# A change to a kernel

A Trainium2 kernel in Tile for eight cores. Each change is traced through the code before it is run; then its result is given, and at the end why.

## The inputs

From the reference program:

~~~python
kernel_name = 'mk_xattn_seq_d1_seqx_r4_cb2151'
~~~

The reference program's inputs, by name, type and shape, before any split over the cores:

~~~text
x: bfloat16 [128, 128, 256]
ctx_1024: bfloat16 [128, 128, 256]
L0_xattn_ln1_g: bfloat16 [256]
L0_xattn_ln1_b: bfloat16 [256]
L0_xattn_ln2_g: bfloat16 [256]
L0_xattn_ln2_b: bfloat16 [256]
L0_xattn_ln3_g: bfloat16 [256]
L0_xattn_ln3_b: bfloat16 [256]
L0_xattn_a1_wq: bfloat16 [256, 256]
L0_xattn_a1_wk: bfloat16 [256, 256]
L0_xattn_a1_wv: bfloat16 [256, 256]
L0_xattn_a1_wo: bfloat16 [256, 256]
L0_xattn_a1_bo: bfloat16 [256]
L0_xattn_a2_wq: bfloat16 [256, 256]
L0_xattn_a2_wk: bfloat16 [256, 256]
L0_xattn_a2_wv: bfloat16 [256, 256]
L0_xattn_a2_wo: bfloat16 [256, 256]
L0_xattn_a2_bo: bfloat16 [256]
L0_xattn_ff_w1: bfloat16 [256, 2048]
L0_xattn_ff_b1: bfloat16 [2048]
L0_xattn_ff_w2: bfloat16 [1024, 256]
L0_xattn_ff_b2: bfloat16 [256]
L0_xattn_d_q1: bfloat16 [1]
L0_xattn_d_k1: bfloat16 [1]
L0_xattn_d_v1: bfloat16 [1]
L0_xattn_d_w1: bfloat16 [1]
L0_xattn_d_q2: bfloat16 [1]
L0_xattn_d_k2: bfloat16 [1]
L0_xattn_d_v2: bfloat16 [1]
L0_xattn_d_w2: bfloat16 [1]
~~~

## The kernel

This version passes the check below. Parts that the changes do not touch are left out, as marked.

~~~python
import numpy as np
import concourse.bass as bass
import concourse.tile as tile
from concourse import mybir
from concourse.masks import make_identity
DT = mybir.dt
A = mybir.AluOpType
AF = mybir.ActivationFunctionType
F32, BF, F16, I8, I16, I32 = DT.float32, DT.bfloat16, DT.float16, DT.int8, DT.int16, DT.int32
NB = 16
NG = 4
D = 256
FF = 1024
KS = 4096.0
EPS = 1e-5
def input_shard_spec():
    return {}
def general_path(nc, tc, fb, ps, x_all, c_all, out, W, vec, bo, dl, rdl, odv, par, epst, ident):
    out_r = out[:, :, :].rearrange("b p d -> (b p) d")
    def ptile(nm, dt=F32, n=512):
        return ps.tile([128, n], dt, name=nm, bufs=2)
    sc, rdw = [], []
    for a in range(2):
        s_ = fb.tile([128, 1], F32, name=f"fs{a}")
        nc.vector.tensor_scalar(out=s_[:], in0=dl[:, 4 * a:4 * a + 1], scalar1=dl[:, 4 * a + 1:4 * a + 2], scalar2=0.25,
                                op0=A.mult, op1=A.mult)
        sc.append(s_)
    vz = fb.tile([128, 8, 48], BF, name="vz")
    nc.vector.memset(vz[:], 0.0)
    with tc.For_i(0, 128, 1) as b:
        rows = bass.ds(b * 128, 128)
        xb = fb.tile([128, D], BF, name="xb")
        nc.sync.dma_start(xb[:], x_all[rows, :])
        cb = fb.tile([128, D], BF, name="cb")
        nc.sync.dma_start(cb[:], c_all[rows, :])
        xf = fb.tile([128, D], F32, name="xf")
        nc.vector.tensor_copy(xf[:], xb[:])
        def tr(src, dst, gam=None, bet=None):
            tp = ptile("mm", BF, 1024)
            for k in range(2):
                nc.tensor.transpose(tp[:, k * 128:(k + 1) * 128], src[:, k * 128:(k + 1) * 128], ident[:])
            for k in range(2):
                if gam is None:
                    nc.vector.tensor_copy(dst[:, k, :], tp[:, k * 128:(k + 1) * 128])
                else:
                    nc.vector.tensor_scalar(out=dst[:, k, :], in0=tp[:, k * 128:(k + 1) * 128], scalar1=gam[:, k:k + 1],
                                            scalar2=bet[:, k:k + 1], op0=A.mult, op1=A.add)
        def ln(n, i):
            stt = fb.tile([128, 6], F32, name="fstt")
            nc.vector.bn_stats(out=stt[:], in_=xf[:])
            mv = fb.tile([128, 2], F32, name="fmv")
            nc.vector.bn_aggr(out=mv[:], in_=stt[:])
            lv = fb.tile([128, 1], F32, name="flv")
            nc.scalar.activation(lv[:], mv[:, 1:2], AF.Ln, bias=epst[:])
            rs = fb.tile([128, 1], F32, name="frs")
            nc.scalar.activation(rs[:], lv[:], AF.Exp, scale=-0.5)
            hn = fb.tile([128, D], BF, name="fhn")
            nc.vector.tensor_scalar(out=hn[:], in0=xf[:], scalar1=mv[:, 0:1], scalar2=rs[:], op0=A.subtract, op1=A.mult)
            hT = fb.tile([128, 2, 128], BF, name=f"fhT{n}")
            tr(hn[:], hT, vec[f"ln{n}_g"], vec[f"ln{n}_b"])
            nc.vector.tensor_tensor(out=xf[:], in0=xf[:], in1=bo[i][:], op=A.add)
            return hT
        cT = fb.tile([128, 2, 128], BF, name="fcT")
        tr(cb[:], cT)
        for a in range(2):
            hT = ln(a + 1, a)
            kvT = hT if a == 0 else cT
            def proj(w, src, rd):
                p = ptile("mm")
                for m in range(2):
                    for k in range(2):
                        nc.tensor.matmul(p[:, m * 128:(m + 1) * 128], lhsT=w[:, k, m * 128:(m + 1) * 128], rhs=src[:, k, :],
                                         start=(k == 0), stop=(k == 1))
                q8 = fb.tile([128, 2, 128], I8, name="fq8", bufs=2)
                nc.scalar.activation(q8[:], p[:, 0:256].rearrange("p (m n) -> p m n", m=2), AF.Identity, scale=rd)
                return q8
            q8 = proj(W[f"a{a + 1}_wq"], hT, rdl[:, 4 * a:4 * a + 1])
            qT = fb.tile([128, 2, 128], BF, name="fqT")
            nc.vector.tensor_copy(qT[:], q8[:])
            k8 = proj(W[f"a{a + 1}_wk"], kvT, rdl[:, 4 * a + 1:4 * a + 2])
            kT = []
            for pr in range(2):
                t = fb.tile([128, 2, 128], BF, name=f"fkT{pr}")
                nc.vector.tensor_scalar(out=t[:], in0=k8[:], scalar1=par[:, pr:pr + 1], scalar2=None, op0=A.mult)
                kT.append(t)
            p = ptile("mm")
            for k in range(2):
                nc.tensor.matmul(p[:, 0:256], lhsT=kvT[:, k, :], rhs=W[f"a{a + 1}_wv"][:, k, :], start=(k == 0), stop=(k == 1))
            v8 = fb.tile([128, 256], I8, name="fv8")
            nc.scalar.activation(v8[:], p[:, 0:256], AF.Identity, scale=rdl[:, 4 * a + 2:4 * a + 3])
            nc.vector.tensor_copy(vz[:].rearrange("p q (a c) -> p q a c", a=3)[:, :, 0:3:2, :],
                                  v8[:].rearrange("p (q a c) -> p q a c", a=2, c=16))
            sim = fb.tile([128, 16, 128], F32, name="fsim")
            for gq in range(4):
                S = ps.tile([128, 4, 128], F32, name="s0")
                for hh in range(4):
                    m, pr = hh // 2, hh % 2
                    nc.tensor.matmul(S[:, hh, :], lhsT=qT[32 * gq:32 * gq + 32, m, :], rhs=kT[pr][32 * gq:32 * gq + 32, m, :],
                                     start=True, stop=True)
                nc.vector.tensor_scalar(out=sim[:, 4 * gq:4 * gq + 4, :], in0=S[:], scalar1=sc[a][:], scalar2=None, op0=A.mult)
            red = fb.tile([128, 16], F32, name="fred", bufs=2)
            nc.vector.tensor_reduce(out=red[:], in_=sim[:], axis=mybir.AxisListType.X, op=A.max)
            nc.vector.tensor_tensor(out=sim[:], in0=sim[:], in1=red[:, :, None].to_broadcast([128, 16, 128]), op=A.subtract)
            nc.scalar.activation(sim[:], sim[:], AF.Exp)
            sm = fb.tile([128, 16], F32, name="fsm")
            nc.vector.tensor_reduce(out=sm[:], in_=sim[:], axis=mybir.AxisListType.X, op=A.add)
            ri = fb.tile([128, 16], F32, name="fri")
            nc.vector.reciprocal(ri[:], sm[:])
            nc.vector.tensor_tensor(out=sim[:], in0=sim[:], in1=ri[:, :, None].to_broadcast([128, 16, 128]), op=A.mult)
            pi_ = fb.tile([128, 16, 128], I32, name="fpi")
            nc.vector.tensor_scalar(out=pi_[:], in0=sim[:], scalar1=rdl[:, 4 * a + 3:4 * a + 4], scalar2=None, op0=A.mult)
            pq = fb.tile([128, 16, 128], BF, name="fpq")
            nc.vector.tensor_scalar(out=pq[:], in0=pi_[:], scalar1=0.0, scalar2=255.0, op0=A.max, op1=A.min)
            pp = fb.tile([128, 16, 128], BF, name="fpp")
            for hf in range(2):
                tp = ptile("mm", BF, 1024)
                for h in range(8):
                    nc.tensor.transpose(tp[:, h * 128:(h + 1) * 128], pq[:, hf * 8 + h, :], ident[:])
                nc.vector.tensor_copy(pp[:, hf * 8:hf * 8 + 8, :], tp[:].rearrange("p (h i) -> p h i", h=8))
            o = ps.tile([128, 2, 2, 128], F32, name="acc", bufs=2)
            for m in range(2):
                for pr in range(2):
                    for gq in range(4):
                        nc.tensor.matmul(o[32 * gq:32 * gq + 32, m, 0, :], lhsT=vz[:, m * 4 + gq, pr * 16:pr * 16 + 32],
                                         rhs=pp[:, 4 * gq + m * 2 + pr, :], start=(pr == 0), stop=(pr == 1), tile_position=(0, 32 * gq))
            oT = fb.tile([128, 2, 128], BF, name="foT")
# ... lines 127 to 132 left out
        u = fb.tile([128, 8, 128], BF, name="fu")
        for j in range(8):
# ... lines 135 to 139 left out
            ge = fb.tile([128, 128], BF, name="fge")
# ... lines 141 to 146 left out
        yb = fb.tile([128, D], BF, name="fyb")
        nc.vector.tensor_tensor(out=yb[:], in0=p[:, 0:256], in1=xf[:], op=A.add)
        nc.sync.dma_start(out_r[rows, :], yb[:])
LAT = 0.16
class Buf:
    __slots__ = ("tag", "users", "t")
    def __init__(self, tag):
        self.tag, self.users, self.t = tag, [], None
class Op:
    __slots__ = ("name", "alts", "deps", "prio", "alloc", "uses", "lat", "mode", "gate", "end", "eng", "start", "hook", "seq")
class Plan:
    def __init__(self, bufs):
        self.ops, self.bufs, self.slack = [], bufs, SLACK
        self.prog, self.window, self.stop = 0, WIN, 32
    def op(self, name, alts, deps=(), prio=0.0, alloc=(), uses=(), lat=0.0, mode=None, gate=None, hook=None):
        o = Op()
        o.name, o.alts, o.prio, o.lat, o.mode, o.gate, o.hook = name, alts, prio, lat, mode, gate, hook
        o.deps = [d for d in deps if d is not None]
        o.alloc, o.uses = list(alloc), list(uses)
        o.end = o.eng = o.start = None
        o.seq = len(self.ops)
        for b in o.alloc + o.uses:
            b.users.append(o)
        self.ops.append(o)
        return o
    def run(self):
        free, live = {}, {t: [] for t in self.bufs}
        todo, order, mode = list(self.ops), [], "E"
        while todo:
            cand = {}
            for o in todo:
                if self.prog < self.stop and o.prio > self.prog + self.window:
                    continue
                if any(d.end is None for d in o.deps) or (o.gate is not None and not o.gate()):
                    continue
                t0, ok = 0.0, True
                for b in o.alloc:
                    lv, n = live[b.tag], self.bufs[b.tag]
# ... lines 185 to 218 left out
        return order
def c_act(n, psum=True, ptr=0):
    return ((61 if psum else 112) + n + 112 * ptr) / 1200.0
def c_dve(n, mode=1, psum=False, ptr=0):
    return ((62 if psum else 66) + 58 * ptr + n / mode) / 960.0
def c_pe(cols, tiled=False):
    return cols / 1950.0 + (0.1 if tiled else 0.03)
def kernel(tc, ins, outs):
    nc = tc.nc
    P = "L0_xattn_"
    x_all = ins["x"][:, :, :].rearrange("b p d -> (b p) d")
    c_all = ins["ctx_1024"][:, :, :].rearrange("b p d -> (b p) d")
    out = outs[0]
    out_v = out[:, :, :].rearrange("(r b) p d -> p r b d", r=8)
    from contextlib import ExitStack
    with ExitStack() as st:
        cpool = st.enter_context(tc.tile_pool(name="cst", bufs=1))
        big = st.enter_context(tc.tile_pool(name="big", bufs=1))
        ek0 = st.enter_context(tc.tile_pool(name="ek0", bufs=1))
        wk = st.enter_context(tc.tile_pool(name="wk", bufs=2))
        fk = st.enter_context(tc.tile_pool(name="fk", bufs=2))
        at = st.enter_context(ExitStack())
        ak = at.enter_context(tc.tile_pool(name="ak", bufs=2))
        ps = st.enter_context(tc.tile_pool(name="ps", bufs=1, space=bass.MemoryType.PSUM))
        dr = st.enter_context(tc.tile_pool(name="dr", bufs=4, space=bass.MemoryType.DRAM))
        e0 = st.enter_context(ExitStack())
        BUFS = {"s0": 1, "s1": 1, "mm": 2, "acc": 2, "hn": 2, "hT": 4, "qT": 2, "kT0": 2, "kT1": 2, "cT": 2, "c_sb": 2,
                "q8": 4, "v8": 3, "e": 5, "rb": 4, "ti": 2, "pp": 3, "oT": 2, "u": 2, "ge": 3, "yo": 4, "ls": 2, "r": 2,
# ... lines 247 to 249 left out
        ACT, DVE, POOL, PE, SP, NIL = "ACT", "DVE", "POOL", "PE", "SP", "NIL"
        W, vec = {}, {}
        pid = nc.sync.partition_id()
        xr = big.tile([128, NB, D], F32, name="xr")
        vps = [big.tile([128, 4, 8, 48], BF, name=f"vp{i}") for i in range(BUFS["vp"])]
        nvp = [0]
        dl_b = cpool.tile([128, 8], BF, name="dl_b")
        dl = cpool.tile([128, 8], F32, name="dl")
        rdl = cpool.tile([128, 8], F32, name="rdl")
        ident = cpool.tile([128, 128], BF, name="ident")
        par = cpool.tile([128, 2], F32, name="par")
        kmask = [cpool.tile([128, 2], F32, name=f"km{a}") for a in range(2)]
        odv = [cpool.tile([128, 1], F32, name=f"od{a}") for a in range(2)]
        mhalf = cpool.tile([128, 4], F32, name="mhalf")
        epst = cpool.tile([128, 1], F32, name="epst")
        zero = cpool.tile([128, 1], F32, name="zero")
        oneh = cpool.tile([128, 8, 32], BF, name="oneh")
        gi = cpool.tile([1, 1], I32, name="gi")
        def load_delta(eng, i):
            nm = ("d_q1", "d_k1", "d_v1", "d_w1", "d_q2", "d_k2", "d_v2", "d_w2")[i]
            eng.dma_start(dl_b[:, i:i + 1], ins[P + nm][:].rearrange("(o k) -> o k", o=1).partition_broadcast(128))
        def conv_delta(a, lo, hi):
            nc.vector.tensor_copy(dl[:, lo:hi], dl_b[:, lo:hi])
            nc.vector.reciprocal(rdl[:, lo:hi], dl[:, lo:hi])
        def masks(a):
            cc = cpool.tile([128, 1], F32, name=f"cc{a}")
            nc.vector.tensor_tensor(out=cc[:], in0=dl[:, 4 * a:4 * a + 1], in1=dl[:, 4 * a + 1:4 * a + 2], op=A.mult)
            nc.vector.tensor_scalar(out=kmask[a][:], in0=par[:], scalar1=cc[:], scalar2=0.25 * KS, op0=A.mult, op1=A.mult)
        def mk_odv(a):
            nc.vector.tensor_tensor(out=odv[a][:], in0=dl[:, 4 * a + 2:4 * a + 3], in1=dl[:, 4 * a + 3:4 * a + 4], op=A.mult)
        def mk_guard():
            gv = cpool.tile([1, 4], F32, name="gv")
            for a in range(2):
                nc.vector.tensor_tensor(out=gv[:, a:a + 1], in0=dl[0:1, 4 * a:4 * a + 1], in1=dl[0:1, 4 * a + 1:4 * a + 2], op=A.mult)
                nc.vector.tensor_copy(gv[:, 2 + a:3 + a], dl[0:1, 4 * a + 3:4 * a + 4])
            gf = cpool.tile([1, 8], F32, name="gf")
            for k, (lo, lim, o_) in enumerate(((0, 36.0 / 65536.0, A.is_lt), (0, 1e-7, A.is_gt), (2, 1e-4, A.is_gt), (2, 1e3, A.is_lt))):
                nc.vector.tensor_scalar(out=gf[:, 2 * k:2 * k + 2], in0=gv[:, lo:lo + 2], scalar1=lim, scalar2=None, op0=o_)
            gs = cpool.tile([1, 1], F32, name="gs")
            nc.vector.tensor_reduce(out=gs[:], in_=gf[:], axis=mybir.AxisListType.X, op=A.add)
            nc.vector.tensor_copy(gi[:], gs[:])
        def setup_dve():
            nc.vector.memset(epst[:], EPS)
            nc.vector.memset(zero[:], 0.0)
            nc.vector.memset(mhalf[:], -0.5)
            for v in vps:
                nc.vector.memset(v[:, :, :, 16:32], 0.0)
        def setup_pool():
            make_identity(nc, ident[:])
            nc.gpsimd.memset(oneh[:], 0.0)
            for hh in range(8):
                nc.gpsimd.memset(oneh[:, hh, hh:hh + 1], 1.0)
            nc.gpsimd.memset(oneh[:, 0, 8:32], 1.0)
        pi = cpool.tile([128, 1], I32, name="pi")
        def setup_par():
            pa = cpool.tile([128, 1], I32, name="pa")
            nc.vector.tensor_scalar(out=pa[:], in0=pi[:], scalar1=16, scalar2=None, op0=A.bitwise_and)
            nc.vector.tensor_scalar(out=par[:, 1:2], in0=pa[:], scalar1=1.0 / 16, scalar2=None, op0=A.mult)
            nc.vector.tensor_scalar(out=par[:, 0:1], in0=par[:, 1:2], scalar1=-1.0, scalar2=1.0, op0=A.mult, op1=A.add)
        def load_vec(eng, nm, k):
            t = cpool.tile([128, k], BF, name="vb_" + nm)
            eng.dma_start(t[:], ins[P + nm][:].rearrange("(k p) -> p k", p=128))
            vec[nm] = (t, cpool.tile([128, k], F32, name="vf_" + nm))
        def cvt_vec(nm):
            t, f = vec[nm]
            nc.gpsimd.tensor_copy(f[:], t[:])
            vec[nm] = f
        def load_w(nm, k, n):
            t = W[nm] = cpool.tile([128, k, n], BF, name="w_" + nm)
            nc.sync.dma_start(t[:], ins[P + nm][:, :].rearrange("(k p) n -> p k n", p=128))
        bo = [cpool.tile([128, D], BF, name=f"bc{i}") for i in range(3)]
        def load_bc(i):
            nc.sync.dma_start(bo[i][:], ins[P + ("a1_bo", "a2_bo", "ff_b2")[i]][:].rearrange("(o k) -> o k", o=1).partition_broadcast(128))
        dma = lambda nm, fn, prio, kb, deps=(), **k: op(nm, [(SP, 0.45, fn)], deps, prio, lat=2.1 + kb / 330.0, **k)
        pool_ = lambda nm, fn, dur, prio, deps=(), **k: op(nm, [(POOL, dur, fn)], deps, prio, **k)
        dve_ = lambda nm, fn, dur, prio, deps=(), **k: op(nm, [(DVE, dur, fn)], deps, prio, **k)
        d_pid = op("pid", [(SP, 1.0, lambda: None)], prio=-99)
        o_tab = op("tab", [(ACT, 1.3, lambda: nc.scalar.preload_act_table_set("natural_log_exp_and_others"))], prio=-99)
        d_dl = [op(f"dl{i}", [(ACT, 0.4, lambda i=i: load_delta(nc.scalar, i))], prio=-98 + i, lat=2.2) for i in range(3)]
        x_g, x_op = {}, {}
        def load_x(g, ts):
            if g not in x_g:
                x_g[g] = big.tile([128, 4, D], BF, name="x_sb", bufs=BUFS["x_sb"])
            n = len(ts)
            nc.sync.dma_start(x_g[g][:, ts[0]:ts[0] + n, :],
                              x_all[bass.ds(pid * 2048 + g * 512 + ts[0] * 128, n * 128), :].rearrange("(t p) d -> p t d", p=128))
        for h in range(2):
            for t in (2 * h, 2 * h + 1):
                x_op[0, t] = None
            o = dma(f"x0{h}", lambda h=h: load_x(0, (2 * h, 2 * h + 1)), -90 + h, 128, [d_pid])
            x_op[0, 2 * h] = x_op[0, 2 * h + 1] = o
        w_op = {}
        def wload(nm, k, n, prio):
            w_op[nm] = dma(nm, lambda: load_w(nm, k, n), prio, k * n * 2 * 128 / 1024.0)
        for i, nm in enumerate(("a1_wq", "a1_wk", "a1_wv")):
            wload(nm, 2, D, -80 + i)
        for g in range(1, NG):
            o = dma(f"x{g}", lambda g=g: load_x(g, (0, 1, 2, 3)), -70 + 2 * g if g < 2 else 4 * g - 9, 256, [d_pid])
            for t in range(4):
                x_op[g, t] = o
        for i in range(3, 8):
            d_dl.append(dma(f"dl{i}", lambda i=i: load_delta(nc.sync, i), -60 + i, 1))
        o_iota = pool_("iota", lambda: nc.gpsimd.iota(pi[:], [[0, 1]], base=0, channel_multiplier=1), 0.2, -99)
        v_op = {}
# ... lines 354 to 356 left out
        for i, (nm, k) in enumerate((("ln2_g", 2), ("ln2_b", 2), ("ln3_g", 2), ("ln3_b", 2), ("ff_b1", 16))):
            o = dma(nm, lambda nm=nm, k=k: load_vec(nc.sync, nm, k), 2.0 + i, 30)
            v_op[nm] = pool_("cv" + nm, lambda nm=nm: cvt_vec(nm), 0.15, 4.0 + i, [o])
        bo_op = [dma(f"bo{i}", lambda i=i: load_bc(i), (-50, 3, 9)[i], 64) for i in range(3)]
        o_id = pool_("setup_pool", setup_pool, 1.2, -95)
        o_sd = dve_("setup_dve", setup_dve, 1.6, -99)
# ... lines 363 to 373 left out
        def tile_of(pool, L, key, buf, shape, dt):
            L[key] = pool.tile(shape, dt, name=buf, bufs=BUFS[buf])
        def layer_norm(i, g, prio, src_of, src_ops, parts=((0, 1, 2, 3),)):
            L = {}
# ... lines 378 to 384 left out
            for pi_, ts in enumerate(parts):
                n = len(ts)
                K = {}
                def stats(ts, K=K, n=n, first=True):
                    if first:
                        K["mv"] = wk.tile([128, n, 2], F32, name=f"mv{n}", bufs=6)
                    for t in ts:
                        stt = wk.tile([128, 6], F32, name="stt", bufs=4)
                        nc.vector.bn_stats(out=stt[:], in_=src_of(t))
                        nc.vector.bn_aggr(out=K["mv"][:, t - K["t0"], :], in_=stt[:])
                K["t0"] = ts[0]
                so, prev = [], None
                for c0 in range(0, n, 2):
                    prev = dve_(f"st{i}{g}{ts[c0]}", lambda tt=ts[c0:c0 + 2], f=(c0 == 0), stats=stats: stats(tt, first=f), 0.92, prio + 0.1,
                                [src_ops[t] for t in ts[c0:c0 + 2]] + [prev])
                    so.append(prev)
                def rstd_pool(K=K, n=n):
                    ve = wk.tile([128, n], F32, name="ve", bufs=4)
                    nc.gpsimd.tensor_scalar(out=ve[:], in0=K["mv"][:, :, 1], scalar1=EPS, scalar2=None, op0=A.add)
                    rs = K["rs"] = wk.tile([128, n], F32, name="rsp", bufs=6)
                    nc.gpsimd.tensor_tensor(out=rs[:], in0=ve[:], in1=mhalf[:, 0:n], op=A.pow)
                    nb = wk.tile([128, n], F32, name="nb", bufs=4)
                    nc.gpsimd.tensor_tensor(out=nb[:], in0=K["mv"][:, :, 0], in1=rs[:], op=A.mult)
                    K["nn"] = wk.tile([128, n], F32, name="nn", bufs=6)
                    nc.gpsimd.tensor_scalar(out=K["nn"][:], in0=nb[:], scalar1=-1.0, scalar2=None, op0=A.mult)
                def rstd_act(K=K, n=n):
                    lv = wk.tile([128, n], F32, name="lv", bufs=2)
                    nc.scalar.activation(lv[:], K["mv"][:, :, 1], AF.Ln, bias=epst[:])
                    K["rs"] = wk.tile([128, n], F32, name="rs", bufs=2)
                    nc.scalar.activation(K["rs"][:], lv[:], AF.Exp, scale=-0.5)
# ... lines 415 to 420 left out
                    def ap_pool(t=t, K=K):
                        k = t - K["t0"]
                        nc.gpsimd.tensor_scalar(out=L["hn"][:, t, :], in0=src_of(t), scalar1=K["rs"][:, k:k + 1],
                                                scalar2=K["nn"][:, k:k + 1], op0=A.mult, op1=A.add)
                    def ap_dve(t=t, K=K, fast=fast):
                        k = t - K["t0"]
                        if fast:
                            nc.vector.tensor_scalar(out=L["hn"][:, t, :], in0=src_of(t), scalar1=K["mv"][:, k, 0:1],
                                                    scalar2=K["rs"][:, k:k + 1], op0=A.subtract, op1=A.mult)
                        else:
                            nc.vector.tensor_scalar(out=L["hn"][:, t, :], in0=src_of(t), scalar1=K["rs"][:, k:k + 1],
                                                    scalar2=K["nn"][:, k:k + 1], op0=A.mult, op1=A.add)
# ... lines 433 to 437 left out
                T = {}
                def tr(ts=ts, T=T, n=n):
                    T["tp"] = ps.tile([128, 2, n * 128], BF, name="mm", bufs=BUFS["mm"])
                    for k in range(2):
                        for t in ts:
                            nc.tensor.transpose(T["tp"][:, k, (t - ts[0]) * 128:(t - ts[0] + 1) * 128], L["hn"][:, t, k * 128:(k + 1) * 128], ident[:])
                to = op(f"tr{i}{g}{pi_}", [(PE, c_pe(n * 256), tr)], [applied[t] for t in ts] + [o_id], prio + 0.5, alloc=[btp], uses=[bhn])
                evs = []
                for k in range(2):
                    def ev(eng, k=k, ts=ts, T=T, n=n):
                        gam, bet = vec[f"ln{i + 1}_g"][:, k:k + 1], vec[f"ln{i + 1}_b"][:, k:k + 1]
                        dst = L["hT"][:, k, ts[0] * 128:(ts[0] + n) * 128]
                        if eng == ACT:
                            nc.scalar.activation(dst, T["tp"][:, k, :], AF.Identity, scale=gam, bias=bet)
                        else:
                            nc.vector.tensor_scalar(out=dst, in0=T["tp"][:, k, :], scalar1=gam, scalar2=bet, op0=A.mult, op1=A.add)
                    evs.append(op(f"hT{i}{g}{pi_}{k}", [(DVE, c_dve(n * 128, 2, True, 2), lambda ev=ev: ev(DVE)),
                                                       (ACT, c_act(n * 128, True, 2), lambda ev=ev: ev(ACT), PEN[3])],
                                  [to, ahT, v_op[f"ln{i + 1}_g"], v_op[f"ln{i + 1}_b"]], prio + 0.6, uses=[btp, bhT]))
                for t in ts:
# ... lines 458 to 460 left out
                def ab(eng, t=t):
                    eng.tensor_tensor(out=xr[:, 4 * g + t, :], in0=src_of(t), in1=bo[i][:], op=A.add)
# ... lines 463 to 465 left out
        def proj(a, g, wn, L, key, bsrc, deps_of, m, prio, part, di):
            n, c0 = len(part) * 128, part[0] * 128
            bmm, bq = Buf("mm"), Buf("q8")
            T = {}
            def mm():
                T["p"] = ps.tile([128, 512], F32, name="mm", bufs=BUFS["mm"])
                for k in range(2):
                    nc.tensor.matmul(T["p"][:, :n], lhsT=W[wn][:, k, m * 128:(m + 1) * 128], rhs=L[key][:, k, c0:c0 + n],
                                     start=(k == 0), stop=(k == 1))
            def ev(eng):
                T["q8"] = ak.tile([128, 512], I8, name="q8", bufs=BUFS["q8"])
                rd = rdl[:, di:di + 1]
                if eng == ACT:
                    nc.scalar.activation(T["q8"][:, :n], T["p"][:, :n], AF.Identity, scale=rd)
                else:
                    nc.vector.tensor_scalar(out=T["q8"][:, :n], in0=T["p"][:, :n], scalar1=rd, scalar2=None, op0=A.mult)
            o = op(f"pj{wn}{g}{m}", [(PE, c_pe(2 * n), mm)], deps_of + [w_op[wn]], prio, alloc=[bmm], uses=[bsrc])
            e_ = op(f"pe{wn}{g}{m}", [(ACT, c_act(n, True, 1), lambda: ev(ACT)), (DVE, c_dve(n, 1, True, 1), lambda: ev(DVE), PEN[2])],
                    [o, o_cd if di < 3 else o_cd2], prio + 0.05, alloc=[bq], uses=[bmm])
            return T, e_, bq, n, c0
        units = []
        for a, g in ORDER:
# ... lines 488 to 491 left out
        def prep(a, g, prio):
# ... lines 493 to 506 left out
            else:
                kv, kvkey, kprio = {}, "cT", prio - 1.5
                bc, bkv, btp = Buf("c_sb"), Buf("cT"), Buf("mm")
                def lc():
                    kv["c"] = ak.tile([128, 4, D], BF, name="c_sb", bufs=BUFS["c_sb"])
                    nc.sync.dma_start(kv["c"][:], c_all[bass.ds(pid * 2048 + g * 512, 512), :].rearrange("(t p) d -> p t d", p=128))
                lo = dma(f"c{g}", lc, prio - 3, 256, [d_pid], alloc=[bc])
                def tr():
                    kv["tp"] = ps.tile([128, 2, 512], BF, name="mm", bufs=BUFS["mm"])
                    for k in range(2):
                        for t in range(4):
                            nc.tensor.transpose(kv["tp"][:, k, t * 128:(t + 1) * 128], kv["c"][:, t, k * 128:(k + 1) * 128], ident[:])
# ... lines 519 to 521 left out
                for k in range(2):
                    evs.append(op(f"cT{g}{k}", [(DVE, c_dve(512, 2, True), lambda k=k: nc.vector.tensor_copy(kv["cT"][:, k, :], kv["tp"][:, k, :])),
                                                (ACT, c_act(512), lambda k=k: nc.scalar.activation(kv["cT"][:, k, :], kv["tp"][:, k, :], AF.Copy))],
                                  [to, ca], kprio + 0.1, uses=[btp, bkv]))
                kvdone = {t: evs for t in range(4)}
            G = {}
            bqT, bk0, bk1, bvp = Buf("qT"), Buf("kT0"), Buf("kT1"), Buf("vp")
            def alloc():
                for nm, dt in (("qT", BF), ("kT0", F16), ("kT1", F16)):
                    G[nm] = ak.tile([128, 2, 512], dt, name=nm, bufs=BUFS[nm])
                G["vp"] = vps[nvp[0] % BUFS["vp"]]
                nvp[0] += 1
# ... lines 534 to 537 left out
            for h_, part in enumerate(parts):
                pu = [us[t] for t in part]
                for m in range(2):
                    T, e_, bq, n, c0 = proj(a, g, f"a{a + 1}_wk", kv, kvkey, bkv, kvdone[part[0]], m, kprio + 0.4 + 0.1 * m, part, 4 * a + 1)
                    for pr in range(2):
                        def kc(eng, T=T, n=n, c0=c0, m=m, pr=pr):
                            dst, sc = G[f"kT{pr}"][:, m, c0:c0 + n], kmask[a][:, pr:pr + 1]
                            if eng == ACT:
                                nc.scalar.activation(dst, T["q8"][:, :n], AF.Identity, scale=sc)
                            elif eng == POOL:
                                nc.gpsimd.tensor_scalar(out=dst, in0=T["q8"][:, :n], scalar1=sc, scalar2=zero[:], op0=A.mult, op1=A.add)
                            else:
                                nc.vector.tensor_scalar(out=dst, in0=T["q8"][:, :n], scalar1=sc, scalar2=None, op0=A.mult)
                        o = op(f"kc{a}{g}{m}{pr}", [(DVE, c_dve(n, 2, False, 1), lambda kc=kc: kc(DVE)), (ACT, c_act(n, False, 1), lambda kc=kc: kc(ACT), PEN[1]), (POOL, 0.05 + n * 0.00137, lambda kc=kc: kc(POOL), PEN[4])],
                               [e_, al, o_km[a]], kprio + 0.45 + 0.1 * m, uses=[bq, (bk0, bk1)[pr]])
                        for u in pu:
                            u["qdeps"].append(o)
                    T, e_, bq, n, c0 = proj(a, g, f"a{a + 1}_wq", L, "hT", bhT, hdone[part[0]], m, prio + 1.4 + 0.1 * m, part, 4 * a)
                    def qc(eng, T=T, n=n, c0=c0, m=m):
                        eng.tensor_copy(G["qT"][:, m, c0:c0 + n], T["q8"][:, :n])
                    o = op(f"qc{a}{g}{m}", [(POOL, 0.03 + n / 960.0, lambda qc=qc: qc(nc.gpsimd)), (DVE, c_dve(n, 2), lambda qc=qc: qc(nc.vector), PEN[0])],
                           [e_, al], prio + 1.45 + 0.1 * m, uses=[bq, bqT])
                    for u in pu:
                        u["qdeps"].append(o)
                for tt in range(part[0] // 2, (part[-1] + 1) // 2):
                    bmm, bv8, T = Buf("mm"), Buf("v8"), {}
                    def vm(tt=tt, T=T):
                        T["p"] = ps.tile([128, 512], F32, name="mm", bufs=BUFS["mm"])
                        for t2 in range(2):
                            t = 2 * tt + t2
                            for k in range(2):
                                nc.tensor.matmul(T["p"][:, t2 * 256:(t2 + 1) * 256], lhsT=kv[kvkey][:, k, t * 128:(t + 1) * 128],
                                                 rhs=W[f"a{a + 1}_wv"][:, k, :], start=(k == 0), stop=(k == 1))
                    def ve(eng, T=T):
                        T["v8"] = ak.tile([128, 512], I8, name="v8", bufs=BUFS["v8"])
                        rd = rdl[:, 4 * a + 2:4 * a + 3]
                        if eng == ACT:
                            nc.scalar.activation(T["v8"][:], T["p"][:], AF.Identity, scale=rd)
                        else:
                            nc.vector.tensor_scalar(out=T["v8"][:], in0=T["p"][:], scalar1=rd, scalar2=None, op0=A.mult)
                    vpr = kprio + 2.0 + 0.2 * tt
                    o = op(f"vm{a}{g}{tt}", [(PE, c_pe(1024), vm)], kvdone[2 * tt] + [w_op[f"a{a + 1}_wv"]], vpr, alloc=[bmm], uses=[bkv])
                    e_ = op(f"ve{a}{g}{tt}", [(ACT, c_act(512, True, 1), lambda ve=ve: ve(ACT)), (DVE, c_dve(512, 1, True, 1), lambda ve=ve: ve(DVE), PEN[2])],
                            [o, o_cd if a == 0 else o_cd2], vpr + 0.05, alloc=[bv8], uses=[bmm])
                    for t2 in range(2):
                        t = 2 * tt + t2
                        def vc(eng, t=t, t2=t2, T=T):
                            dst = G["vp"][:, t, :, :].rearrange("p q (a c) -> p q a c", a=3)
                            eng.tensor_copy(dst[:, :, 0:3:2, :], T["v8"][:, t2 * 256:(t2 + 1) * 256].rearrange("p (q a c) -> p q a c", a=2, c=16))
                        us[t]["vdeps"].append(op(f"vc{a}{g}{t}", [(POOL, 0.34, lambda vc=vc: vc(nc.gpsimd)), (DVE, 0.34, lambda vc=vc: vc(nc.vector), PEN[0])],
                                                 [e_, al, o_sd], vpr + 0.1, uses=[bv8, bvp]))
        S_ = {"burst": None, "qk": 0, "gel": 0}
        can_qk = lambda: S_["burst"] is None
        can_exp = lambda: S_["gel"] == 0
        def bump(k, v):
            def f():
                S_[k] += v
            return f
        last_qk = [None]
        def exp_done():
            S_["qk"] -= 1
            pl.prog += 0.5
        def unit(i):
            u = units[i]
            a, G, b4 = u["a"], u["G"], u["b"] % 4
            u["be"] = be = Buf("e")
            ea = op(f"ea{i}", [(NIL, 0, lambda: tile_of(ak, u, "e", "e", [128, 4, 4, 128], BF))], u["qdeps"][:1] + [last_ea[0]], i, alloc=[be])
            last_ea[0] = ea
            u["ex"] = []
            for h in range(2):
                bs = Buf(f"s{h}")
                def qk(h=h):
                    S = u["S", h] = ps.tile([128, 2, 4, 128], F32, name=f"s{h}")
                    for hh in range(4):
                        m, pr = hh // 2, hh % 2
                        for g2 in range(2):
                            gq = 2 * h + g2
                            nc.tensor.matmul(S[:, g2, hh, :], lhsT=G[f"kT{pr}"][32 * gq:32 * gq + 32, m, b4 * 128:(b4 + 1) * 128],
                                             rhs=G["qT"][32 * gq:32 * gq + 32, m, b4 * 128:(b4 + 1) * 128], start=True, stop=True)
                def ex(h=h):
                    nc.scalar.activation(u["e"][:, 2 * h:2 * h + 2, :, :], u["S", h][:], AF.Exp, scale=1.0 / KS)
                q = op(f"qk{i}{h}", [(PE, c_pe(512, True), qk)], u["qdeps"] + [last_qk[0]], i, alloc=[bs], uses=u["bufs"], gate=can_qk, hook=bump("qk", 1))
                last_qk[0] = q
                u["ex"].append(op(f"ex{i}{h}", [(ACT, c_act(1024), ex)], [q, ea, o_tab], i + 0.05, uses=[bs, be], mode="E", gate=can_exp, hook=exp_done))
        def pair(p):
            us = units[2 * p:2 * p + 2]
            i1 = 2 * p + 1
            a, g, G = us[0]["a"], us[0]["g"], us[0]["G"]
            bsm, bls, br = Buf("acc"), Buf("ls"), Buf("r")
            T = {}
            def sums():
                T["sm"] = ps.tile([128, 128], F32, name="acc", bufs=BUFS["acc"])
                for bb, u in enumerate(us):
                    for hh in range(4):
                        k = 4 * bb + hh
                        for gq in range(4):
                            nc.tensor.matmul(T["sm"][32 * gq:32 * gq + 32, :], lhsT=oneh[:, k, :], rhs=u["e"][:, gq, hh, :],
                                             start=(k == 0), stop=(k == 7), tile_position=(0, 32 * gq))
            def lnr():
                ls = ak.tile([128, 128], F32, name="ls", bufs=BUFS["ls"])
                nc.scalar.activation(ls[:], T["sm"][:], AF.Ln, scale=dl[:, 4 * a + 3:4 * a + 4])
                T["r"] = ak.tile([128, 128], BF, name="r", bufs=BUFS["r"])
                nc.scalar.activation(T["r"][:], ls[:], AF.Exp, scale=-1.0)
            def rdma():
                T["rd"] = dr.tile([128, 128], BF, name="rd")
                nc.sync.dma_start(T["rd"][:], T["r"][:])
            o = op(f"sm{p}", [(PE, 0.9, sums)], us[0]["ex"] + us[1]["ex"] + [o_id], i1 + 0.3, alloc=[bsm], uses=[u["be"] for u in us])
            o = op(f"lnr{p}", [(ACT, 0.62, lnr)], [o, o_cd2], i1 + 0.2, alloc=[bls, br], uses=[bsm], mode="E", gate=can_exp)
            o = dma(f"rd{p}", rdma, i1, 32, [o], uses=[br])
            pps = []
            for bb, u in enumerate(us):
                brb, bti, bpp = Buf("rb"), Buf("ti"), Buf("pp")
                def rbd(bb=bb, u=u):
                    u["rb"] = ak.tile([128, 2048], BF, name="rb", bufs=BUFS["rb"])
                    nc.sync.dma_start(u["rb"][:].rearrange("p (g n) -> p g n", g=4),
                                      T["rd"][:].rearrange("(o g x) i -> o g (x i)", o=1, g=4)[:, :, bb * 512:(bb + 1) * 512].partition_broadcast(128))
                def ti(eng, u=u):
                    u["ti"] = ak.tile([128, 2048], I16, name="ti", bufs=BUFS["ti"])
                    eng.tensor_tensor(out=u["ti"][:], in0=u["e"][:].rearrange("p a b c -> p (a b c)"), in1=u["rb"][:], op=A.mult)
                def pq(u=u):
                    u["pp"] = ak.tile([128, 4, 4, 128], BF, name="pp", bufs=BUFS["pp"])
                    nc.vector.tensor_scalar(out=u["pp"][:].rearrange("p a b c -> p (a b c)"), in0=u["ti"][:], scalar1=255.0, scalar2=None, op0=A.min)
                r = dma(f"rb{p}{bb}", rbd, i1 + 0.1 * bb, 512, [o], alloc=[brb])
                t = op(f"ti{p}{bb}", [(DVE, 1.14, lambda ti=ti: ti(nc.vector)), (POOL, 4.75, lambda ti=ti: ti(nc.gpsimd), PEN[5])], [r], i1 + 1 + 0.1 * bb, alloc=[bti], uses=[brb, u["be"]])
                pps.append(dve_(f"pp{p}{bb}", pq, 0.61, i1 + 1 + 0.1 * bb, [t], alloc=[bpp], uses=[bti]))
                u["bpp"] = bpp
            bo_, boT, bmm = Buf("acc"), Buf("oT"), Buf("mm")
            def av():
                o_ = T["o"] = ps.tile([128, 2, 2, 128], F32, name="acc", bufs=BUFS["acc"])
                for bb, u in enumerate(us):
                    for m in range(2):
                        for pr in range(2):
                            for gq in range(4):
                                nc.tensor.matmul(o_[32 * gq:32 * gq + 32, m, bb, :], lhsT=G["vp"][:, u["b"] % 4, m * 4 + gq, pr * 16:pr * 16 + 32],
                                                 rhs=u["pp"][:, gq, m * 2 + pr, :], start=(pr == 0), stop=(pr == 1), tile_position=(0, 32 * gq))
            def oev(eng):
                T["oT"] = ak.tile([128, 2, 256], BF, name="oT", bufs=BUFS["oT"])
                src = T["o"][:].rearrange("p m b i -> p m (b i)")
                if eng == ACT:
                    nc.scalar.activation(T["oT"][:], src, AF.Identity, scale=odv[a][:])
                else:
                    nc.vector.tensor_scalar(out=T["oT"][:], in0=src, scalar1=odv[a][:], scalar2=None, op0=A.mult)
            def wo():
                T["p"] = ps.tile([128, 512], F32, name="mm", bufs=BUFS["mm"])
                for bb in range(2):
                    for m in range(2):
                        nc.tensor.matmul(T["p"][:, bb * 256:(bb + 1) * 256], lhsT=T["oT"][:, m, bb * 128:(bb + 1) * 128],
                                         rhs=W[f"a{a + 1}_wo"][:, m, :], start=(m == 0), stop=(m == 1))
            def res():
                b = us[0]["b"]
                nc.vector.tensor_tensor(out=xr[:, b:b + 2, :], in0=T["p"][:].rearrange("p (a b) -> p a b", a=2), in1=xr[:, b:b + 2, :], op=A.add)
            t0 = us[0]["b"] % 4
            o = op(f"av{p}", [(PE, 1.0, av)], pps + us[0]["vdeps"] + us[1]["vdeps"], i1 + 1.5, alloc=[bo_], uses=[us[0]["bpp"], us[1]["bpp"], us[0]["bvp"]])
            o = op(f"oT{p}", [(ACT, c_act(512, True, 1), lambda: oev(ACT)), (DVE, c_dve(512, 1, True, 1), lambda: oev(DVE), PEN[2])], [o, o_od[a]], i1 + 1.5,
                   alloc=[boT], uses=[bo_])
            o = op(f"wo{p}", [(PE, c_pe(1024), wo)], [o, w_op[f"a{a + 1}_wo"]], i1 + 1.6, alloc=[bmm], uses=[boT])
            o = dve_(f"res{p}", res, 0.61, i1 + 1.6, [o, xr_op[g, t0], xr_op[g, t0 + 1]], uses=[bmm])
            xr_op[g, t0] = xr_op[g, t0 + 1] = o
            return o
        YO, cch, cc_st = {}, {}, ExitStack()
        pool_ops = []
        def open_cc(k):
            if k:
                cc_st.close()
                at.close()
                ek1 = e0.enter_context(tc.tile_pool(name="ek1", bufs=1, reuse_waits="tile"))
                cch["every"] += [ek1.tile([128, 8, 2, D], BF, name=f"ev{c}") for c in range(4, 8)]
            else:
                cch["every"] = [ek0.tile([128, 8, 2, D], BF, name=f"ev{c}") for c in range(4)]
            cch["cc"] = cc_st.enter_context(tc.collective(replica_groups=[list(range(8))], shared_outs=[e_[:] for e_ in cch["every"][4 * k:4 * k + 4]], sems=4))
        def send(c, k):
            cc, ev = cch["cc"], cch["every"][k]
            sem = cc.sems[k % 4]
            inc = cc.remote_dma_broadcast_einops(ev[:].rearrange("p r t d -> p r (t d)"), YO[c][:].rearrange("p t d -> p (t d)"),
                                                 remote_sem=sem, repeat="R p f -> S p R f")
            cc.wait_inc(sem, inc, acquire=[ev[:]])
        def ff_group(g, n, prio, opened):
            last = n == NG - 1
            L, hdone, bhT, res = layer_norm(2, g, prio, lambda t: xr[:, 4 * g + t, :], {t: xr_op[g, t] for t in range(4)})
            bu, U, us_, hs = Buf("u"), {}, [], hdone[0]
            ua = op(f"ua{g}", [(NIL, 0, lambda: tile_of(fk, U, "u", "u", [128, 8, 512], BF))], hs, prio + 0.9, alloc=[bu])
            prev = None
            for jj in range(4):
                bsg, bsa, T = Buf("s0"), Buf("s1"), {}
                def f1(q_, jj=jj, T=T):
                    ga = T[q_] = ps.tile([128, 2, 512], F32, name=f"s{q_}")
                    for jx in range(2):
                        mt = 2 * jj + jx + (0 if q_ else 8)
                        for k in range(2):
                            nc.tensor.matmul(ga[:, jx, :], lhsT=W["ff_w1"][:, k, mt * 128:(mt + 1) * 128],
                                             rhs=L["hT"][:, k, :], start=(k == 0), stop=(k == 1))
                def h1(jj=jj):
                    S_["gel"] += 2
                    S_["burst"] = g
                def h2(jj=jj):
                    if jj == 3:
                        S_["burst"] = None
                og = op(f"fg{g}{jj}", [(PE, c_pe(2048), lambda f1=f1: f1(0))], hs + [w_op["ff_w1"], prev], prio + 1.0 + 0.02 * jj, alloc=[bsg], uses=[bhT],
                        gate=(lambda: S_["qk"] == 0 and S_["burst"] is None) if jj == 0 else None, hook=h1)
                oa = prev = op(f"fa{g}{jj}", [(PE, c_pe(2048), lambda f1=f1: f1(1))], [og], prio + 1.01 + 0.02 * jj, alloc=[bsa], uses=[bhT], hook=h2)
                for jx in range(2):
                    j, bg = 2 * jj + jx, Buf("ge")
                    def gl(j=j, jx=jx, T=T):
                        T["ge", jx] = fk.tile([128, 512], BF, name="ge", bufs=BUFS["ge"])
                        nc.scalar.activation(T["ge", jx][:], T[0][:, jx, :], AF.Gelu, bias=vec["ff_b1"][:, 8 + j:9 + j])
                    def mu(j=j, jx=jx, T=T):
                        nc.vector.scalar_tensor_tensor(out=U["u"][:, j, :], in0=T[1][:, jx, :], scalar=vec["ff_b1"][:, j:j + 1],
                                                       in1=T["ge", jx][:], op0=A.add, op1=A.mult)
                    o = op(f"gl{g}{j}", [(ACT, c_act(512, True, 1), gl)], [og, v_op["ff_b1"]], prio - 8.0, alloc=[bg], uses=[bsg], mode="G", hook=bump("gel", -1))
                    us_.append(dve_(f"mu{g}{j}", mu, c_dve(512, 1, True, 1), prio - 8.0, [o, oa, ua], uses=[bg, bsa, bu]))
            for t2 in range(2):
                c, k, bmm, byo, T = 2 * g + t2, 2 * n + t2, Buf("mm"), Buf("yo"), {}
                def f2(bb, t2=t2, T=T):
                    if bb == 0:
                        T["p"] = ps.tile([128, 512], F32, name="mm", bufs=BUFS["mm"])
                    t = 2 * t2 + bb
                    for k in range(8):
                        nc.tensor.matmul(T["p"][:, bb * 256:(bb + 1) * 256], lhsT=U["u"][:, k, t * 128:(t + 1) * 128],
                                         rhs=W["ff_w2"][:, k, :], start=(k == 0), stop=(k == 7))
                def yo(c=c, T=T):
                    YO[c] = fk.tile([128, 2, D], BF, name="yo", bufs=BUFS["yo"])
                    nc.vector.tensor_tensor(out=YO[c][:], in0=T["p"][:].rearrange("p (a b) -> p a b", a=2), in1=xr[:, 2 * c:2 * c + 2, :], op=A.add)
                o = op(f"f2{c}", [(PE, c_pe(2048), lambda f2=f2: f2(0))], us_ + [w_op["ff_w2"]], prio + 2.0, alloc=[bmm], uses=[bu])
                o = op(f"f3{c}", [(PE, c_pe(2048), lambda f2=f2: f2(1))], [o], prio + 2.0, uses=[bu, bmm])
                o = dve_(f"yo{c}", yo, 0.61, prio + 2.0, [o, res[2 * t2], res[2 * t2 + 1]], alloc=[byo], uses=[bmm])
                o = op(f"send{c}", [(POOL, 0.3, lambda c=c, k=k: send(c, k))], [o, opened[k // 4]], prio + 2.0, lat=6.0, uses=[byo])
                for bb in range(2):
                    x_ = dma(f"out{c}{bb}", lambda c=c, k=k, bb=bb: nc.sync.dma_start(out_v[:, :, 2 * c + bb, :], cch["every"][k][:, :, bb, :]), prio + 4, 512, [o])
                    if k < 4:
                        pool_ops.append(x_)
        opened = [op("cc0", [(NIL, 0, lambda: open_cc(0))], prio=-99), None]
        done_pairs = []
        for k, (a, g) in enumerate(ORDER):
            prep(a, g, 4 * k - LEAD)
            for i in range(4 * k, 4 * k + 4):
                unit(i)
            done_pairs += [pair(2 * k), pair(2 * k + 1)]
        ffo = [g for a, g in ORDER if a == 1]
        for n, g in enumerate(ffo):
            if n == 2:
                opened[1] = op("cc1", [(NIL, 0, lambda: open_cc(1))], [o for o in pl.ops if o.name[:2] != "cc"] and (done_pairs + pool_ops), 30)
            ff_group(g, n, 4 * ORDER.index((1, g)) + FFOFF[n], opened)
        order = pl.run()
        SPAN[0] = (pl.span, pl)
        engs = {mybir.EngineType.PE, mybir.EngineType.Activation, mybir.EngineType.DVE, mybir.EngineType.Pool, mybir.EngineType.SP}
        with tc.manual_schedule(engines=engs):
            mode = "E"
            for o, fn in order:
                if o.mode == "E" and mode == "G":
                    nc.scalar.preload_act_table_set("natural_log_exp_and_others")
                mode = o.mode or mode
                fn()
        cc_st.close()
        n_ok = nc.values_load(gi[0:1, 0:1], min_val=0, max_val=8)
        e0.close()
        with tc.If(n_ok < 8) as _:
            with tc.tile_pool(name="fb", bufs=1) as fb:
                general_path(nc, tc, fb, ps, x_all, c_all, out, W, vec, bo, dl, rdl, odv, par, epst, ident)
ORDER = [(0, 0), (0, 1), (0, 2), (0, 3), (1, 0), (1, 1), (1, 2), (1, 3)]
LEAD = 6.0
FFOFF = (13, 9, 15, 6)
SPAN = [None]
PEN = [0, 1.5, 0.3, 0, 0, 2]
WIN, SLACK = 6, 0.15
~~~

## The check

Each version is built for the chip and then run in the instruction-level simulator with its race detector on. The run must end, and the outputs must be finite and agree with the reference within bounds. A version can fail by a data race, a semaphore race, a deadlock, NaN or inf, wrong values, a read of memory that it has not written, or a refusal by the build. The simulator fills memory that was never written with NaN and refuses most reads of bytes that still belong to an earlier tile. Tile gives a tile its slot at its first write; tiles of one tag take their slots in the order in which the code first writes them, while other ready work may be reordered; a deadlock over slots is found when the kernel is built.

## Change 1, to the kernel above

~~~diff
--- before.py
+++ after.py
@@ -2,6 +2,7 @@
 import concourse.bass as bass
 import concourse.tile as tile
 from concourse import mybir
+from concourse.libnrt import PhysicalAddress, get_dma_mask_from_physical, logical_to_physical_core_id
 from concourse.masks import make_identity
 DT = mybir.dt
 A = mybir.AluOpType
@@ -704,13 +705,27 @@
                 cch["every"] += [ek1.tile([128, 8, 2, D], BF, name=f"ev{c}") for c in range(4, 8)]
             else:
                 cch["every"] = [ek0.tile([128, 8, 2, D], BF, name=f"ev{c}") for c in range(4)]
-            cch["cc"] = cc_st.enter_context(tc.collective(replica_groups=[list(range(8))], shared_outs=[e_[:] for e_ in cch["every"][4 * k:4 * k + 4]], sems=4))
+            cch["cc"] = cc_st.enter_context(tc.collective(replica_groups=[list(range(8))], shared_outs=[e_[:] for e_ in cch["every"][4 * k:4 * k + 4]], sems=4, alternate_barrier_sems=True))
         def send(c, k):
             cc, ev = cch["cc"], cch["every"][k]
             sem = cc.sems[k % 4]
-            inc = cc.remote_dma_broadcast_einops(ev[:].rearrange("p r t d -> p r (t d)"), YO[c][:].rearrange("p t d -> p (t d)"),
-                                                 remote_sem=sem, repeat="R p f -> S p R f")
-            cc.wait_inc(sem, inc, acquire=[ev[:]])
+            for arm in tc.SwitchCoreId([mybir.EngineType.Pool], n=ARMS):
+                rank = arm.logical % 8
+                first = PhysicalAddress.from_phys(logical_to_physical_core_id(arm.logical - rank, arm.node_id_4, trn_type="TRN2"), node_id=arm.node_id_4)
+                assert first.rid == arm.pa.rid
+                mask = get_dma_mask_from_physical(arm.pa.phys, first.phys)
+                cc.remote_dma(ev[:, rank, :, :].rearrange("p t d -> p (t d)"), YO[c][:].rearrange("p t d -> p (t d)"),
+                              remote_sem=sem, pid=first.pnc, routing_id=first.rid, dma_engine_mask=mask)
+                if rank == 0:
+                    total = 0
+                    for r in range(8):
+                        ph = logical_to_physical_core_id(arm.logical + r, arm.node_id_4, trn_type="TRN2")
+                        total += bin(get_dma_mask_from_physical(ph, first.phys)).count("1")
+                    cc.wait_inc(sem, total, acquire=[ev[:]])
+        def store(c, k, bb):
+            for arm in tc.SwitchCoreId([mybir.EngineType.SP], n=ARMS):
+                if arm.logical % 8 == 0:
+                    nc.sync.dma_start(out_v[:, :, 2 * c + bb, :], cch["every"][k][:, :, bb, :])
         def ff_group(g, n, prio, opened):
             last = n == NG - 1
             L, hdone, bhT, res = layer_norm(2, g, prio, lambda t: xr[:, 4 * g + t, :], {t: xr_op[g, t] for t in range(4)})
@@ -762,7 +777,7 @@
                 o = dve_(f"yo{c}", yo, 0.61, prio + 2.0, [o, res[2 * t2], res[2 * t2 + 1]], alloc=[byo], uses=[bmm])
                 o = op(f"send{c}", [(POOL, 0.3, lambda c=c, k=k: send(c, k))], [o, opened[k // 4]], prio + 2.0, lat=6.0, uses=[byo])
                 for bb in range(2):
-                    x_ = dma(f"out{c}{bb}", lambda c=c, k=k, bb=bb: nc.sync.dma_start(out_v[:, :, 2 * c + bb, :], cch["every"][k][:, :, bb, :]), prio + 4, 512, [o])
+                    x_ = dma(f"out{c}{bb}", lambda c=c, k=k, bb=bb: store(c, k, bb), prio + 4, 512, [o])
                     if k < 4:
                         pool_ops.append(x_)
         opened = [op("cc0", [(NIL, 0, lambda: open_cc(0))], prio=-99), None]
@@ -799,3 +814,4 @@
 SPAN = [None]
 PEN = [0, 1.5, 0.3, 0, 0, 2]
 WIN, SLACK = 6, 0.15
+ARMS = 128
~~~

### Trace

**Step 1: the hunks in order.**
- The import adds three names that map core ids to physical cores and DMA masks.
- `open_cc` adds `alternate_barrier_sems=True` to both collectives, which have four semaphores each.
- `send` drops the broadcast for a `SwitchCoreId` on Pool with one `remote_dma` per arm and `wait_inc` only where `rank == 0`. It touches `YO[c]`, `ev[:, rank]` and `cc.sems[k % 4]`.
- `store` is new: a `SwitchCoreId` on SP. Only arms with `arm.logical % 8 == 0` emit the DMA from `every[k]` to `out_v`.
- The `out{c}{bb}` op now calls `store`.
- `ARMS = 128` is new, at module level.

**Step 2: names.** Are the new names bound when read? `send` and `store` read `ARMS` when they are called inside `kernel`, and `ARMS` is assigned at module level at import. `c`, `k` and `bb` are passed by `lambda c=c, k=k, bb=bb: store(c, k, bb)`. `PhysicalAddress`, `logical_to_physical_core_id` and `get_dma_mask_from_physical` come from the import. Nothing is unbound.

**Step 3: shapes.** `YO[c]` is `[128, 2, 256]` BF, so `"p t d -> p (t d)"` gives `[128, 512]`. `ev` is `[128, 8, 2, 256]`, and `ev[:, rank, :, :]` is `[128, 2, 256]`, also `[128, 512]` after the rearrange. Each partition is one contiguous 1024-byte run. Rank 0 fills bytes 0..1023 of each partition, rank 3 fills 3072..4095, rank 7 fills 7168..8191. The eight writers are disjoint and cover all 8192 bytes. Dim 0 remains the partitions, so the Trainium skill's warning about later dims stepping partitions is not met. Both sides are SBUF and BF, so there is no cast and no PSUM operand.

**Step 4: which rows land where.** Core inputs are rows `pid * 2048 + g * 512`, and `out_v` is `"(r b) p d -> p r b d"` with `r=8`, giving 16 blocks of 128 rows per r. Data of rank r must sit at `ev[:, r]`. For logical 0..7, `arm.logical % 8` is 0..7, matching `pid` if logical and partition ids agree. The old form placed the sender's R in the same third position (`"R p f -> S p R f"`). For c=0, bb=1 the store writes block 1 of all r; for c=7, bb=1 it writes block 15. On rank 0 all 16 blocks of all eight r are written, over eight values of c and two of bb.

**Step 5: the target core.** For logical 5, rank = 5, and `first` is built from logical 0 on the same node. `pid=first.pnc` and `routing_id=first.rid` name core 0. For logical 13, rank = 5 and `first` comes from logical 8. The assert needs the eight cores of one chip to share a routing id, and a group of eight consecutive logical ids is what `list(range(8))` forms. The overview's eight cores per chip agree with groups of eight. The numeric mapping is not in the printed lines.

**Step 6: semaphore count.** Does `total` equal what arrives? Sender r uses `get_dma_mask_from_physical(arm.pa.phys, first.phys)`. Rank 0 adds, for r = 0..7, the set bits of `get_dma_mask_from_physical(ph, first.phys)`, with `ph` from `arm.logical + r`. First trip: r=0, core 0 to itself. Middle: r=4. Last: r=7. Each pair has the same arguments as the sender's if `arm.pa.phys` is the physical id of `arm.logical`. If each selected engine posts one increment, the sum is exact. The Trainium skill says each participating engine posts a strongly ordered +1 after its data, and that only the full count means landed. The wait asks for the full sum, so a partial arrival cannot meet it. Whether `remote_dma` increments by the popcount is not printed.

**Step 7: one semaphore for several sends?** k = 0..3 use `sems[0..3]` of the first collective; k = 4..7 use `sems[0..3]` of the second. Each is met by one send per core. `wait_inc` is traced in arms 0, 8, ... 120; if it kept a trace-time running sum, arm 0 is traced first and still starts from zero. Within a collective, no other send's increments can fill that count.

**Step 8: running ahead.** Ranks 1..7 no longer wait in `send`. Can rank 5 disturb the second collective? It may reach `open_cc(1)` while a slower rank is still in the first phase. A shared barrier semaphore could then receive second-phase signals early, and `alternate_barrier_sems=True` separates the two. `ev4..ev7` of rank 0 occupy memory freed by `at.close()`. Before another core may write there, rank 0 must have joined the second barrier, and its Pool waits for k = 0..3 precede that in code. `cc1` also depends on `done_pairs + pool_ops`, which includes the k < 4 stores. The barrier's own instructions are not printed; as named, the order holds.

**Step 9: reads of the gathered tile.** `store` on rank 0 reads `every[k]`. Its writers are remote, and the ordering edge is `acquire=[ev[:]]` in `wait_inc`, in the Pool arm of the same core. The plan op `out` depends on `send`, and the dependency tracker sees the acquire as the tile's write before SP's read. On ranks 1..7 neither acquire nor read runs, so their never-written `ev` is not touched.

**Step 10: slots of `YO`.** `bufs=4` with eight tiles: the fifth `yo` reuses the first's slot. The fifth write needs the first remote send's read to be over. The source is an operand of `remote_dma`, as it was of the broadcast, so the tracker records the read; when local completion is signalled is not visible. On rank 0 the full wait also covers its own send. For ranks 1..7 it rests on that tracking.

**Step 11: hang.** Could an arm leave a counterpart waiting? Rank 0 waits for eight senders, and every core executes exactly one arm containing one `remote_dma`, since ids 0..127 are covered. No rank other than 0 waits for data. SP arms with no DMA simply fall through, and the tracker must balance its ticks across arms. No cycle is seen. Crossbar transposes are absent, since transposes here are TensorE ones, so the skill's transpose and remote-write hang does not apply.

**Step 12: output on the other ranks.** Previously each core stored all of `out`. Now ranks 1..7 store nothing unless `n_ok < 8` runs `general_path`. If the comparison reads every core's `out`, seven of them hold unwritten NaN. The check says only that the outputs must agree; the printed code does not say whose copy is read. The inputs are replicated and the result is gathered whole, which fits a reader that takes the first core's copy.

**Step 13: weighing.** No certain fault was found in shapes, counts, slots or order. The riskiest new access is rank 0's read of `every[k]`, closed by `cc.wait_inc(sem, total, acquire=[ev[:]])` with the full sum. The remaining risks are the unwritten `out` on ranks 1..7 (NaN, if those are compared), then the builder's handling of conditional sends and of `YO` reuse. The forecast is a pass, with moderate confidence.

Verdict before the run: it passes the check (chance of passing: 62 in 100).

### Result

The version passed the check.

## Why change 1 passed

A near version read memory that it had not written, or went out of bounds:

~~~text
concourse.bass_interp.WorkerFailure: Worker process crashed during simulation: 7 (exit code 1)
Worker 7 raised RuntimeError: Attempt to read data for sbuf tensor ev0_151 (id: 28) accessed memory that's uninitialized
~~~

From that version to this one:

~~~diff
--- before.py
+++ after.py
@@ -706,5 +706,5 @@
             else:
                 cch["every"] = [ek0.tile([128, 8, 2, D], BF, name=f"ev{c}") for c in range(4)]
-            cch["cc"] = cc_st.enter_context(tc.collective(replica_groups=[list(range(8))], shared_outs=[e_[:] for e_ in cch["every"][4 * k:4 * k + 4]], sems=4))
+            cch["cc"] = cc_st.enter_context(tc.collective(replica_groups=[list(range(8))], shared_outs=[e_[:] for e_ in cch["every"][4 * k:4 * k + 4]], sems=4, alternate_barrier_sems=True))
         def send(c, k):
             cc, ev = cch["cc"], cch["every"][k]
@@ -723,4 +723,8 @@
                         total += bin(get_dma_mask_from_physical(ph, first.phys)).count("1")
                     cc.wait_inc(sem, total, acquire=[ev[:]])
+        def store(c, k, bb):
+            for arm in tc.SwitchCoreId([mybir.EngineType.SP], n=ARMS):
+                if arm.logical % 8 == 0:
+                    nc.sync.dma_start(out_v[:, :, 2 * c + bb, :], cch["every"][k][:, :, bb, :])
         def ff_group(g, n, prio, opened):
             last = n == NG - 1
@@ -774,5 +778,5 @@
                 o = op(f"send{c}", [(POOL, 0.3, lambda c=c, k=k: send(c, k))], [o, opened[k // 4]], prio + 2.0, lat=6.0, uses=[byo])
                 for bb in range(2):
-                    x_ = dma(f"out{c}{bb}", lambda c=c, k=k, bb=bb: nc.sync.dma_start(out_v[:, :, 2 * c + bb, :], cch["every"][k][:, :, bb, :]), prio + 4, 512, [o])
+                    x_ = dma(f"out{c}{bb}", lambda c=c, k=k, bb=bb: store(c, k, bb), prio + 4, 512, [o])
                     if k < 4:
                         pool_ops.append(x_)
~~~

The easiest place to break is a read of `every[k]` on a core that receives nothing. Every sender aims its `remote_dma` at `first`, the core whose `arm.logical % 8` is 0, so on the other seven ranks no printed line fills `ev`. The rule comes from the message: initialized bytes are required for a plain DMA's read of an SBUF tile. `if arm.logical % 8 == 0:` in `store` keeps the load from `cch["every"][k]` off those ranks.

The near version issued `nc.sync.dma_start(out_v[:, :, 2 * c + bb, :], cch["every"][k][:, :, bb, :])` on every core. Worker 7 then read `ev0_151` uninitialized, which is rank 6 reading its own empty gather tile. Calling `store` from the `out{c}{bb}` op removes that read.

On rank 0, `cc.wait_inc(sem, total, acquire=[ev[:]])` executes nothing on Pool; it makes later accesses of `ev` wait. The store stands after the Pool switch's join, so it waits for the largest count over the arms, which is `total`. The near version lacked `alternate_barrier_sems=True` too. The message does not bear on it, and no printed run shows whether it is needed.

On a chip. No chip run of this version is shown, and a pass in the simulator leaves that open.

The trace in hindsight. The forecast was right. Step 9 decided it: "neither acquire nor read runs", so the unwritten `ev` is not touched. Step 13 ranked rank 0's read instead of this guard.

Step 8 says "its Pool waits for k = 0..3 precede that", but `wait_inc` itself executes nothing on Pool where it stands in `send`. The printed plan edge of `cc1` is `done_pairs + pool_ops`, where `pool_ops` holds the eight stores for k < 4. Its premise that ranks 1..7 "no longer wait in `send`" is false: the old `wait_inc` held no engine there either. Step 10 is false in "On rank 0 the full wait also covers its own send": the acquire names `ev`, so it does not hold a rewrite of `YO`.

Steps 5, 6, 8, 10, 11 and 12 rest partly on unseen mapping, builder or checker behaviour. The pass settles these for the simulator only. Step 12's reading of the code stands in the passing version: ranks 1 to 7 leave `out` unwritten on the fast path. The check accepted the version, but whose copy it reads is not printed.

To carry over. When a broadcast is narrowed to sends to one core, find every later read of the receive buffer and check that it is guarded to the receiving core. Check as well that the declared count covers all senders and that its acquire list names each buffer relied on.
